# A change to a kernel

A Trainium2 kernel in Tile for eight cores. Each change is traced through the code before it is run; then its result is given, and at the end why.

## The inputs

From the reference program:

~~~python
kernel_name = 'mk_adj_preln_d4_adj_r2_6e7de7'
~~~

The reference program's inputs, by name, type and shape, before any split over the cores:

~~~text
x: bfloat16 [1354, 256]
adj: bfloat16 [1354, 1354]
L0_gnn_t: bfloat16 [1]
L0_gnn_weight: bfloat16 [256, 256]
L1_gnn_W1: bfloat16 [256, 64]
L1_gnn_W2: bfloat16 [64, 64]
L1_gnn_W3: bfloat16 [256, 64]
L1_gnn_U1: bfloat16 [2, 256, 256]
L1_gnn_U2: bfloat16 [2, 256, 256]
L1_gnn_U3: bfloat16 [2, 256, 256]
L1_gnn_gamma: bfloat16 [256]
L1_gnn_beta: bfloat16 [256]
L2_gnn_Wq: bfloat16 [256, 2048]
L2_gnn_Wk: bfloat16 [256, 2048]
L2_gnn_Wv: bfloat16 [256, 2048]
L2_gnn_Wout: bfloat16 [2048, 256]
L3_gnn_W_sa: bfloat16 [256, 256]
L3_gnn_a_sa: bfloat16 [1, 512]
L3_gnn_W_gcnb: bfloat16 [256, 256]
L3_gnn_b_gcnb: bfloat16 [256]
L3_gnn_Wa: bfloat16 [1, 512]
L3_gnn_ba: bfloat16 [1]
L3_gnn_Wb: bfloat16 [1, 512]
L3_gnn_bb: bfloat16 [1]
~~~

## The kernel

This version passes the check below.

~~~python
from concourse import bass, mybir
BF = mybir.dt.bfloat16
F32 = mybir.dt.float32
I16 = mybir.dt.int16
A = mybir.AluOpType
ACT = mybir.ActivationFunctionType
AX = mybir.AxisListType
GROUPS = [list(range(8))]
N, D, H, W, B = 1354, 256, 88, 176, 11
NS = 8 * W
PADQ, PADV = 72, 16
MID = 2.0 ** -6
PARTS = [(0, 60), (60, 60), (120, 56)]
STARTS = [168 * c + (c + 1) // 4 for c in range(8)]
def input_shard_spec():
    return {}
def kernel(tc, ins, outs):
    nc = tc.nc
    pid = nc.partition_id()
    row0 = pid * 168 + (pid + 1) // 4
    off = pid * 10 - ((pid + 1) // 4) * 8
    V, S, G = nc.vector, nc.scalar, nc.gpsimd
    def order(i, after, cls="NoSync"):
        tc.add_manual_dep(i.ins, after.ins.name, mybir.DependencyInfo(getattr(mybir.DependencyClass, cls), mybir.DependencyReason.DATA), reason="placement")
    class T:
        last = None
        @classmethod
        def keep(cls, i):
            if cls.last is not None:
                order(i, cls.last)
            cls.last = i
            return i
        @classmethod
        def matmul(cls, *a, **k):
            return cls.keep(nc.tensor.matmul(*a, **k))
        @classmethod
        def transpose(cls, *a, **k):
            return cls.keep(nc.tensor.transpose(*a, **k))
    stack = []
    def enter(cm):
        stack.append(cm)
        return cm.__enter__()
    def leave():
        stack.pop().__exit__(None, None, None)
    sb = enter(tc.sbuf_pool(name="sb", bufs=1))
    wk = enter(tc.sbuf_pool(name="wk", bufs=2))
    dr = enter(tc.tile_pool(name="dr", bufs=1, space=bass.MemoryType.DRAM))
    p1 = enter(tc.tile_pool(name="p1", bufs=1, reuse_waits="tile"))
    ps = enter(tc.psum_pool(name="psA", bufs=1))
    mbufs = 3
    def bank(dt=F32, tag="m", bufs=None):
        bufs = bufs or mbufs
        return ps.tile([128, 512 if dt == F32 else 1024], dt, name=tag + ("b" if dt == BF else ""), tag=tag, bufs=bufs)
    adj = ins["adj"]
    xo = sb.tile([H, 2, D], BF, name="xo")
    nc.sync.dma_start(out=xo[:], in_=ins["x"][bass.ds(row0, W), :].rearrange("(h p) d -> p h d", h=2))
    adjc = p1.tile([H, 2, N], BF, name="adjc")
    nc.sync.dma_start(out=adjc[:], in_=adj[bass.ds(row0, W), :].rearrange("(h p) c -> p h c", h=2))
    w0 = p1.tile([128, 2, D], BF, name="w0")
    nc.sync.dma_start(out=w0[:], in_=ins["L0_gnn_weight"].rearrange("(k p) c -> p k c", p=128))
    tsb = p1.tile([128, 1], BF, name="tsb")
    nc.sync.dma_start(out=tsb[:], in_=ins["L0_gnn_t"][:].partition_broadcast(128))
    w1 = p1.tile([128, 2, 64], BF, name="w1")
    w3 = p1.tile([128, 2, 64], BF, name="w3")
    w2 = p1.tile([64, 64], BF, name="w2")
    nc.sync.dma_start(out=w1[:], in_=ins["L1_gnn_W1"].rearrange("(k p) c -> p k c", p=128))
    nc.sync.dma_start(out=w3[:], in_=ins["L1_gnn_W3"].rearrange("(k p) c -> p k c", p=128))
    nc.sync.dma_start(out=w2[:], in_=ins["L1_gnn_W2"][:, :])
    bulk = []
    def load(dst, src):
        bulk.append(nc.sync.dma_start(out=dst, in_=src))
    us = [p1.tile([128, 2, 2, D], BF, name="u" + nm) for nm in ("U1", "U2", "U3")]
    gam = p1.tile([H, D], BF, name="gam")
    bet = p1.tile([H, D], BF, name="bet")
    acol = p1.tile([128, 11, W], BF, name="acol")
    wq = sb.tile([128, 2, 2048], BF, name="wq")
    wkk = sb.tile([128, 2, 2048], BF, name="wkk")
    wv = sb.tile([128, 2, 2048], BF, name="wv")
    wout = sb.tile([128, 16, D], BF, name="wout")
    adjf = sb.tile([128, 11, N], BF, name="adjf")
    wsa = sb.tile([128, 2, D], BF, name="wsa")
    asa = sb.tile([128, 2, 2], BF, name="asa")
    wg = sb.tile([128, 2, D + 2], BF, name="wg")
    wab2 = sb.tile([128, 2, 2], BF, name="wab2")
    bab = sb.tile([H, 2], BF, name="bab")
    bgb = sb.tile([H, D], BF, name="bgb")
    def bulk_loads():
        load(acol[:, 0:10, :], adj[0:1280, bass.ds(row0, W)].rearrange("(t p) c -> p t c", p=128))
        load(acol[0:74, 10, :], adj[1280:1354, bass.ds(row0, W)])
        for u, nm in zip(us, ("U1", "U2", "U3")):
            load(u[:], ins["L1_gnn_" + nm].rearrange("s (k p) c -> p s k c", p=128))
        load(adjf[:, 0:5, :], adj[0:640, :].rearrange("(t p) c -> p t c", p=128))
        load(adjf[:, 5:10, :], adj[640:1280, :].rearrange("(t p) c -> p t c", p=128))
        load(adjf[0:74, 10, :], adj[1280:1354, :])
        load(gam[:], ins["L1_gnn_gamma"][:].partition_broadcast(H))
        load(bet[:], ins["L1_gnn_beta"][:].partition_broadcast(H))
        load(wkk[:], ins["L2_gnn_Wk"].rearrange("(k p) c -> p k c", p=128))
        load(wq[:], ins["L2_gnn_Wq"].rearrange("(k p) c -> p k c", p=128))
        load(wv[:], ins["L2_gnn_Wv"].rearrange("(k p) c -> p k c", p=128))
        load(wout[:], ins["L2_gnn_Wout"].rearrange("(k p) c -> p k c", p=128))
        load(wsa[:], ins["L3_gnn_W_sa"].rearrange("(k p) c -> p k c", p=128))
        for lr in range(2):
            for k in range(2):
                load(asa[:, k, lr:lr + 1], ins["L3_gnn_a_sa"][0:1, 256 * lr + 128 * k:256 * lr + 128 * k + 128].rearrange("o p -> p o"))
        load(wg[:, :, 0:D], ins["L3_gnn_W_gcnb"].rearrange("(k p) c -> p k c", p=128))
        for j, nm in enumerate(("L3_gnn_Wa", "L3_gnn_Wb")):
            for k in range(2):
                load(wg[:, k, D + j:D + j + 1], ins[nm][0:1, 128 * k:128 * k + 128].rearrange("o p -> p o"))
                load(wab2[:, k, j:j + 1], ins[nm][0:1, 256 + 128 * k:256 + 128 * k + 128].rearrange("o p -> p o"))
        load(bab[:, 0:1], ins["L3_gnn_ba"][:].partition_broadcast(H))
        load(bab[:, 1:2], ins["L3_gnn_bb"][:].partition_broadcast(H))
        load(bgb[:], ins["L3_gnn_b_gcnb"][:].partition_broadcast(H))
    zero = sb.tile([128, 512], BF, name="zero")
    V.memset(zero[:], 0.0)
    half = sb.tile([128, 2], F32, name="half")
    V.memset(half[:], -0.5)
    idf = sb.tile([128, 128], F32, name="idf")
    V.memset(idf[:], 0.0)
    G.affine_select(out=idf[:], in_=idf[:], compare_op=A.not_equal, fill=1.0, base=0, pattern=[[-1, 128]], channel_multiplier=1)
    idb = sb.tile([128, 128], BF, name="idb")
    ones = sb.tile([128, 128], BF, name="ones")
    xall = [p1.tile([128, B, D + 2], BF, name=f"xall{s}") for s in range(2)]
    ktall = [p1.tile([67, NS], BF, name=f"ktall{s}") for s in range(2)]
    qt = [p1.tile([67, W], BF, name=f"qt{s}") for s in range(2)]
    ET = p1.tile([128, B, 188], BF, name="ET")
    idx = p1.tile([128, 2, 64], BF, name="idx")
    mk = [p1.tile([128, B, n + 4], BF, name=f"mk{g}") for g, (_, n) in enumerate(PARTS)]
    hml = p1.tile([H, 2, 3], BF, name="hml")
    bits = p1.tile([128, 11, 128], BF, name="bits")
    dgs = [p1.tile([128, 64], BF, name=f"dg{g}") for g in range(3)]
    offd = p1.tile([128, 68], BF, name="offd")
    def later_constants():
        def mset(ap, v):
            order(V.memset(ap, v), ln0)
        order(V.tensor_copy(idb[:], idf[:]), ln0)
        for s in range(2):
            mset(xall[s][:, :, D:D + 1], 1.0)
            mset(qt[s][64:67, :], 0.0)
            mset(qt[s][64:65, :], 1.0)
        mset(ones[:], 1.0)
        mset(offd[:], 0.0)
        mset(ET[:, :, W:], 0.0)
        for g in range(3):
            mset(dgs[g][:], 0.0)
        for j, gw in enumerate((60, 56)):
            order(V.tensor_copy(idx[:, j, :], idf[:, 0:64]), ln0)
            mset(idx[:, j, gw:64], 0.0)
        for g, (_, gw) in enumerate(PARTS):
            mset(mk[g][:, :, gw:gw + 4], 1.0)
        mset(hml[:], 1.0)
        for m in range(11):
            mset(bits[:, m, :], 2.0 ** (m - 1))
        V.tensor_scalar(offd[0:64, 0:64], idf[0:64, 0:64], 32768.0, -32768.0, op0=A.mult, op1=A.add)
    for s in range(2):
        G.memset(ktall[s][64:67, :], 1.0)
        G.memset(ktall[s][64:65, :], 0.0)
        for h, R0, n in ((1, 0, 2), (1, 3, 3)):
            c0 = 704 + H * R0 + 80
            G.memset(ktall[s][64:65, 704:NS].rearrange("p (r c) -> p r c", r=8)[:, R0:R0 + n, 80:H], -30000.0)
        for R in (2, 6):
            G.memset(ktall[s][64:65, 704 + H * R + 81:704 + H * R + H], -30000.0)
    def warm(n, cols=512):
        p = bank()
        for _ in range(n):
            T.matmul(p[:, 0:cols], lhsT=zero[:, 0:128], rhs=zero[:, 0:cols], start=True, stop=True)
    def broadcasts(*trip):
        with tc.collective(replica_groups=GROUPS, shared_outs=[t[0] for t in trip], sems=len(trip)) as cc:
            for sem, (dst, src, pat) in zip(cc.sems, trip):
                n = cc.remote_dma_broadcast_einops(dst, src, remote_sem=sem, repeat=pat, **({"sizes": {"b": B}} if "(a b)" in pat else {"sizes": {"h": 2}} if "(h c)" in pat else {}))
                cc.wait_inc(sem, n, acquire=[dst])
    def rows(dst, src):
        return [(dst[64 * h:64 * h + 64], src[:, h, :], "R (a b) d -> S (R a) b d") for h in range(2)]
    def stats(src):
        bs = wk.tile([H, 2, 6], F32, name="bs")
        mv = wk.tile([H, 2, 2], F32, name="mv")
        ve = wk.tile([H, 2], F32, name="ve")
        rs = wk.tile([H, 2], F32, name="rs")
        for h in range(2):
            V.bn_stats(out=bs[:, h, :], in_=src[:, h, :])
        for h in range(2):
            V.bn_aggr(out=mv[:, h, :], in_=bs[:, h, :])
        V.tensor_scalar(ve[:], mv[:, :, 1], 1e-5, None, op0=A.add)
        G.tensor_tensor(rs[:], ve[:], half[0:H, :], op=A.pow)
        return mv, rs
    def ln_relu(src, dst, f32=None):
        mv, rs = stats(src)
        c = wk.tile([H, 2, D], F32, name="lnt")
        for h in range(2):
            V.tensor_scalar(c[:, h, :], src[:, h, :], mv[:, h, 0:1], 0.0, op0=A.subtract, op1=A.max)
        t = f32[:] if f32 is not None else dst
        i = V.tensor_scalar(t[:, 0, :], c[:, 0, :], rs[:, 0:1], None, op0=A.mult)
        S.activation(t[:, 1, :], c[:, 1, :], ACT.Copy, scale=rs[:, 1:2])
        if f32 is not None:
            i = V.tensor_copy(dst[:, 0, :], t[:, 0, :])
            S.copy(dst[:, 1, :], t[:, 1, :])
        return i
    def transpose_rows(src, dst, dt=BF, idn=None, evac=None, p=None, p2=None):
        nk = dst.shape[1]
        p = p or bank(dt)
        pv = p[:, 0:nk * W].rearrange("p (k h r) -> p k h r", k=nk, h=2)
        for h in range(2):
            for k in range(nk):
                i = T.transpose(pv[:, k, h, :], src[:, h, 128 * k:128 * k + 128], (idn or idb)[0:H, 0:H])
        (evac or V.tensor_copy)(dst, p[:, 0:nk * W].rearrange("p (k r) -> p k r", k=nk))
    warm(14)
    h0 = p1.tile([H, 2, D], BF, name="h0")
    ln0 = ln_relu(xo, h0[:])
    xfball = p1.tile([128, B, 2 * D], BF, name="xfball")
    h0all = xfball[:].rearrange("p b d -> p (b d)")[:, 0:B * D].rearrange("p (b d) -> p b d", b=B)
    broadcasts(*rows(h0all, h0))
    later_constants()
    adjw = p1.tile([H, 2, 2, 8, H], BF, name="adjw")
    V.memset(adjw[:, :, 1, 0:7, 80:H], 0.0)
    for k in range(2):
        n = 80 if k else H
        V.tensor_copy(adjw[:, :, k, 0:3, 0:n], adjc[:, :, 0:504].rearrange("p h (r i) -> p h r i", r=3)[:, :, :, H * k:H * k + n])
        V.tensor_copy(adjw[:, :, k, 3:7, 0:n], adjc[:, :, 505:1177].rearrange("p h (r i) -> p h r i", r=4)[:, :, :, H * k:H * k + n])
        V.tensor_copy(adjw[:, :, k, 7, :], adjc[:, :, 1178 + H * k:1266 + H * k])
    V.tensor_copy(adjw[:, :, 1, 2, 80:81], adjc[:, :, 504:505])
    V.tensor_copy(adjw[:, :, 1, 6, 80:81], adjc[:, :, 1177:1178])
    adjT = sb.tile([128, B, W], BF, name="adjT")
    for g in range(3):
        nb = min(4, B - 4 * g)
        p = bank(BF)
        for q in range(nb):
            for h in range(2):
                T.transpose(p[:, W * q + H * h:W * q + H * h + H], adjw[:, h, :, :, :].rearrange("p k r i -> p (k r i)")[:, 4 * g + q::B], idb[0:H, 0:H])
        (S.copy if g == 1 else V.tensor_copy)(adjT[:, 4 * g:4 * g + nb, :].rearrange("p b r -> p (b r)"), p[:, 0:W * nb])
    tsf = p1.tile([128, 2], F32, name="tsf")
    V.tensor_copy(tsf[:, 0:1], tsb[:])
    V.tensor_scalar(tsf[:, 1:2], tsf[:, 0:1], -1.0, 1.0, op0=A.mult, op1=A.add)
    h0T = p1.tile([128, 2, W], BF, name="h0T")
    transpose_rows(h0, h0T[:], evac=lambda o, i: V.tensor_scalar(o, i, tsf[:, 1:2], None, op0=A.mult))
    w1T = p1.tile([64, 2, 128], BF, name="w1T")
    p = bank(BF)
    for k in range(2):
        T.transpose(p[0:64, 128 * k:128 * k + 128], w1[:, k, :], idb[:])
    S.copy(w1T[:].rearrange("p a b -> p (a b)"), p[0:64, 0:256])
    w12 = p1.tile([128, 2, 64], BF, name="w12")
    p = bank()
    for k in range(2):
        T.matmul(p[:, 64 * k:64 * k + 64], lhsT=w1T[:, k, :], rhs=w2[:], start=True, stop=True)
    S.copy(w12[:].rearrange("p a b -> p (a b)"), p[:, 0:128])
    warm(6)
    aggT = p1.tile([128, 2, W], BF, name="aggT")
    p = bank()
    for dch in range(2):
        for b in range(B):
            T.matmul(p[:, W * dch:W * dch + W], lhsT=h0all[:, b, 128 * dch:128 * dch + 128], rhs=adjT[:, b, :], start=b == 0, stop=b == B - 1)
    V.scalar_tensor_tensor(aggT[:], p[:, 0:2 * W].rearrange("p (k r) -> p k r", k=2), tsf[:, 0:1], h0T[:], op0=A.mult, op1=A.add)
    x1 = sb.tile([H, 2, D], F32, name="x1")
    p = bank()
    for h in range(2):
        for k in range(2):
            T.matmul(p[0:H, D * h:D * h + D], lhsT=aggT[:, k, H * h:H * h + H], rhs=w0[:, k, :], start=k == 0, stop=k == 1)
    V.tensor_tensor(x1[:].rearrange("p h d -> p (h d)"), p[0:H, :], xo[:].rearrange("p h d -> p (h d)"), op=A.add)
    warm(9)
    own = [p1.tile([H, 2, D], BF, name=f"xa{s}") for s in range(3)]
    ln_relu(x1, own[0][:])
    xfb = [p1.tile([H, 2, 2 * D], BF, name=f"xfb{s}") for s in range(2)]
    rfb = p1.tile([H, 2, 2], F32, name="rfb")
    zp = None
    Em = p1.tile([128, B, W], BF, name="Em")
    thr = [p1.tile([128, n], BF, name=f"thr{g}") for g, (_, n) in enumerate(PARTS)]
    first = None
    def z_terms(lhs, u, s, n0, nn):
        for h in range(2):
            for k in range(2):
                yield T.matmul(zp[h][0:H, 0:D], lhsT=lhs[:, k, H * h:H * h + H], rhs=u[:, s, k, :], start=n0 + k == 0, stop=n0 + k == nn - 1)
    mbs = p1.tile([128, 17, 677], BF, name="mbs")
    def piece(k):
        t, c0 = k // 2, 677 * (k % 2)
        n = min(128, N - 128 * t)
        return adjf[0:n, t, c0:c0 + 677], mbs[0:n, k - 5 if k > 4 else 0, :]
    def bias_mask(eng, k, after=None):
        src, m = piece(k)
        i = eng.tensor_scalar(m, src, 0.0, -262144.0, op0=A.is_equal, op1=A.mult)
        if after is not None:
            order(i, after, "Sync")
        return i
    def bias_add(k, after=None):
        src, m = piece(k)
        i = G.tensor_tensor(src, src, m, op=A.add)
        if after is not None:
            order(i, after, "Sync")
    gp = [None, None]
    product = None
    def start_product(s):
        nonlocal product
        src = xall[0] if s == 0 else xfball
        nd = D + 1 if s == 0 else 2 * D
        for h in range(2):
            gp[h] = bank(tag=f"q{h}", bufs=1)
        def gen():
            for h in range(2):
                for b in range(B):
                    T.matmul(gp[h][0:H, 0:nd], lhsT=adjT[:, b, H * h:H * h + H], rhs=src[:, b, 0:nd], start=b == 0, stop=b == B - 1)
                    yield
        product = gen()
    def beside(n):
        for _ in range(n):
            next(product, None)
    for s in range(2):
        xT = p1.tile([128, 2, W], BF, name=f"xT{s}")
        if s:
            beside(2)
        transpose_rows(own[s], xT[:])
        if s:
            beside(2)
        p = bank()
        for k in range(2):
            T.matmul(p[0:64, 0:W], lhsT=w3[:, k, :], rhs=xT[:, k, :], start=k == 0, stop=k == 1)
        kown = p1.tile([64, W], BF, name=f"kown{s}")
        kc = V.tensor_copy(kown[:], p[0:64, 0:W])
        if s:
            for k in range(13, 22):
                order(bias_mask(V, k), kc)
        broadcasts((ktall[s][0:64, :].rearrange("p (h r c) -> p h r c", h=2, r=8), kown[:], "R p (h c) -> S p h R c"), *rows(xall[s][:, :, 0:D], own[s]))
        p = bank()
        for k in range(2):
            T.matmul(p[0:64, 0:W], lhsT=w12[:, k, :], rhs=xT[:, k, :], start=k == 0, stop=k == 1)
        S.copy(qt[s][0:64, :], p[0:64, 0:W])
        nm3 = p1.tile([H, 2, 3], F32, name=f"nm3{s}")
        nmx = p1.tile([H, 2], F32, name=f"nmx{s}")
        p = None
        if s:
            beside(6)
        else:
            warm(4)
            start_product(0)
        for h in range(2):
            for c in range(3):
                c1 = min(NS, 512 * c + 512)
                L = bank()
                T.matmul(L[0:H, 0:c1 - 512 * c], lhsT=qt[s][:, H * h:H * h + H], rhs=ktall[s][:, 512 * c:c1], start=True, stop=True)
                r = V.tensor_reduce(nm3[:, h, c:c + 1], L[0:H, 0:c1 - 512 * c], axis=AX.X, op=A.max)
                first = first or r
                if 3 * h + c > 2:
                    beside(2 if s else 3)
            V.tensor_reduce(nmx[:, h:h + 1], nm3[:, h, :], axis=AX.X, op=A.max, negate=True)
            V.tensor_copy(hml[:, h, 1:2], nmx[:, h:h + 1])
            V.tensor_tensor(hml[:, h, 2:3], nmx[:, h:h + 1], hml[:, h, 1:2], op=A.subtract)
        beside(22)
        for h in range(2):
            p = bank(tag="q2", bufs=1)
            T.matmul(p[64:67, 0:H], lhsT=hml[:, h, :], rhs=idb[0:H, 0:H], start=True, stop=True)
            qrow = V.tensor_copy(qt[s][64:67, H * h:H * h + H], p[64:67, 0:H])
        if s == 0:
            bulk_loads()
            for i in bulk:
                tc.add_manual_dep(i.ins, first.ins.name, mybir.DependencyInfo(mybir.DependencyClass.Sync, mybir.DependencyReason.DATA), reason="bulk loads after the first gathers")
        dm = bank(tag="q2", bufs=1)
        for g in range(6):
            nb = min(2, B - 2 * g)
            p = bank()
            if g:
                T.matmul(dm[:, 0:256], lhsT=zero[:, 0:128], rhs=zero[:, 0:256], start=True, stop=True)
            for q in range(nb):
                T.matmul(p[:, W * q:W * q + W], lhsT=ktall[s][:, 2 * g + q::B], rhs=qt[s][:], start=True, stop=True)
            lastexp = S.activation(ET[:, 2 * g:2 * g + nb, 0:W], p[:, 0:W * nb].rearrange("p (b r) -> p b r", b=nb), ACT.Exp)
        goal = p1.tile([64, 3], F32, name=f"goal{s}")
        def total(g):
            gw = PARTS[g][1]
            seq("v", V.tensor_scalar(goal[0:gw, g:g + 1], fb[g][0:gw, gw:gw + 1], -0.9, None, op0=A.mult))
        n = D if s == 0 else 2 * D
        ys = []
        for h in range(2):
            y = wk.tile([H, 2 * D + 2], F32, name="y")
            i = V.tensor_tensor(y[:, 0:n], gp[h][0:H, 0:n], own[0][:, h, :] if s == 0 else xfb[0][:, h, :], op=A.add)
            order(i, qrow)
            if s == 0:
                order(V.tensor_copy(rfb[:, h, 0:1], gp[h][0:H, D:D + 1]), qrow)
            ys.append(y)
        def scaled(s=s, ys=ys, lastexp=lastexp):
            for h in range(2):
                for q in range(2):
                    i = G.tensor_scalar(xfb[s][:, h, D * q:D * q + D], ys[h][:, 0:D] if s == 0 else ys[h][:, D * q:D * q + D], rfb[:, h, q:q + 1], None, op0=A.mult)
                    order(i, lastexp)
        if s == 0:
            zp = [bank(tag=f"z{h}", bufs=1) for h in range(2)]
        else:
            scaled()
        dummy = bank()
        def u_products(s=s, xT=xT):
            if s:
                yield from z_terms(xT[:], us[2], 0, 4, 12)
            else:
                p = bank()
                for h in range(2):
                    for t in range(11):
                        kk = min(128, N - 128 * t)
                        T.matmul(p[0:H, 64 * h:64 * h + 64], lhsT=acol[0:kk, t, H * h:H * h + H], rhs=ones[0:kk, 0:64], start=t == 0, stop=t == 10)
                    yield 1
                V.tensor_copy(rfb[:, :, 1], p[0:H, 0:128:64])
                V.tensor_scalar(rfb[:], rfb[:], 1.0, 1e-12, op0=A.add, op1=A.max)
                V.reciprocal(rfb[:], rfb[:])
                scaled()
                broadcasts(*rows(xfball, xfb[0]))
                for _ in range(10):
                    yield None
            fT = p1.tile([128, 4, W], BF, name=f"fT{s}")
            p = bank(BF)
            pv = p[:, 0:4 * W].rearrange("p (k h r) -> p k h r", k=4, h=2)
            for h in range(2):
                for k in range(4):
                    T.transpose(pv[:, k, h, :], xfb[s][:, h, 128 * k:128 * k + 128], idb[0:H, 0:H])
                yield 1
                S.copy(fT[:, :, H * h:H * h + H], pv[:, :, h, :])
            for _ in range(3):
                yield None
            for q in range(2):
                yield from z_terms(fT[:, 2 * q:2 * q + 2, :], us[q], s, (6 if s else 0) + 2 * q, 12)
            while True:
                yield None
        products = u_products()
        chain = {}
        def seq(eng, i):
            if eng in chain:
                order(i, chain[eng])
            chain[eng] = i
            return i
        def above(g):
            g0, gw = PARTS[g]
            return seq("v", V.tensor_tensor(mk[g][:, :, 0:gw], ET[:, :, g0:g0 + gw], thr[g][:].unsqueeze(1).to_broadcast([128, B, gw]), op=A.is_gt))
        def mass(g):
            gw = PARTS[g][1]
            return fb[g][0:gw, 0:gw]
        def masses(g, b0, b1):
            g0, gw = PARTS[g]
            for b in range(b0, b1):
                T.matmul(fb[g][0:68, 0:gw + 2], lhsT=ET[:, b, g0:g0 + 68], rhs=mk[g][:, b, 0:gw + 2], start=False, stop=b == B - 1)
        def decide(g):
            gw = PARTS[g][1]
            return seq("a", S.activation(dgs[g][0:gw, 0:gw], mass(g), ACT.Sign, bias=goal[0:gw, g:g + 1]))
        def add_bit(g, m):
            gw = PARTS[g][1]
            T.matmul(fb[g][:, 256:256 + gw], lhsT=bits[:, m, :], rhs=dgs[g][:, 0:gw], start=True, stop=True)
        def update(g, m):
            gw = PARTS[g][1]
            ti = thr[g][:].bitcast(I16)
            seq("v", V.scalar_tensor_tensor(ti, fb[g][:, 256:256 + gw], (gw - 1) * 2.0 ** (m - 1) - (0 if m else 0.5), ti, op0=A.add, op1=A.add))
        for g in range(3):
            V.memset(thr[g][:], MID)
        fb = [bank(tag=f"q{g}", bufs=1) for g in range(3)]
        for g in range(3):
            above(g)
        steps = [(g, m) for m in range(10, -1, -1) for g in range(3)]
        for j in range(len(steps) + 1):
            prev = steps[j - 1] if j else None
            if j < len(steps):
                g, m = steps[j]
                T.matmul(fb[g][0:68, 0:PARTS[g][1] + 2], lhsT=offd[:], rhs=idx[:, g // 2, 0:PARTS[g][1] + 2], start=True, stop=False)
                masses(g, 0, B)
            if prev:
                add_bit(*prev)
            if j < 3:
                total(g)
            if prev:
                update(*prev)
            if j < len(steps):
                dec = decide(g)
            if next(products) is None:
                nd = 320 if m > 8 else 192
                T.matmul(dummy[:, 0:nd], lhsT=zero[:, 0:128], rhs=zero[:, 0:nd], start=True, stop=True)
            if prev:
                pg, pm = prev
                above(pg)
                if s == 0 and pg == 1 and pm % 2:
                    bias_mask(G, 4 - pm // 2, dec)
                    bias_add(4 - pm // 2)
                if s and pg == 1 and pm > 1:
                    for k in range(5 + 2 * (10 - pm), min(22, 7 + 2 * (10 - pm))):
                        bias_add(k, dec)
                if pm == 0:
                    g0, gw = PARTS[pg]
                    seq("v", V.tensor_tensor(Em[:, :, g0:g0 + gw], mk[pg][:, :, 0:gw], ET[:, :, g0:g0 + gw], op=A.mult))
        for _ in range(4):
            T.matmul(dummy[:, 384:512], lhsT=zero[:, 0:128], rhs=zero[:, 0:128], start=True, stop=True)
        if s == 0:
            for k in range(5, 13):
                seq("v", bias_mask(V, k))
        for h in range(2):
            p = bank()
            for b in range(B):
                T.matmul(p[0:H, 0:D + 1], lhsT=Em[:, b, H * h:H * h + H], rhs=xall[s][:, b, 0:D + 1], start=b == 0, stop=b == B - 1)
            if h and s == 0:
                start_product(1)
                beside(1)
            rc = wk.tile([H, 1], F32, name="rc")
            V.reciprocal(rc[:], p[0:H, D:D + 1])
            if h:
                lastact = S.activation(own[s + 1][:, h, :], p[0:H, 0:D], ACT.Copy, scale=rc[:])
            else:
                V.tensor_scalar(own[s + 1][:, h, :], p[0:H, 0:D], rc[:], None, op0=A.mult)
    aT = p1.tile([128, 2, W], BF, name="aT")
    transpose_rows(own[2], aT[:])
    list(z_terms(aT[:], us[2], 1, 10, 12))
    wsaT = sb.tile([128, 2, D], BF, name="wsaT")
    p = bank(BF)
    for ko in range(2):
        for kd in range(2):
            T.transpose(p[:, 256 * ko + 128 * kd:256 * ko + 128 * kd + 128], wsa[:, kd, 128 * ko:128 * ko + 128], idb[:])
    order(S.copy(wsaT[:].rearrange("p a b -> p (a b)"), p[:, 0:512]), lastact)
    warm(10)
    vecs = sb.tile([128, 2, 4], F32, name="vecs")
    p = bank()
    for kd in range(2):
        for ko in range(2):
            T.matmul(p[:, 2 * kd:2 * kd + 2], lhsT=wsaT[:, ko, 128 * kd:128 * kd + 128], rhs=asa[:, ko, :], start=ko == 0, stop=ko == 1)
    order(S.copy(vecs[:, :, 0:2], p[:, 0:4].rearrange("p (a b) -> p a b", a=2)), lastact)
    order(S.copy(vecs[:, :, 2:4], wab2[:]), lastact)
    warm(16)
    slrep = sb.tile([128, 2, 128], F32, name="slrep")
    onesf = sb.tile([128, 128], F32, name="onesf")
    G.memset(onesf[:], 1.0)
    for k in range(2):
        S.activation(slrep[:, k, :], onesf[:], ACT.Copy, scale=vecs[:, k, 0:1])
    y1 = p1.tile([H, 2, D], F32, name="y1")
    yg = p1.tile([H, 2, D], F32, name="yg")
    for h in range(2):
        V.tensor_tensor(y1[:, h, :], zp[h][0:H, 0:D], own[0][:, h, :], op=A.add)
    mv, rs = stats(y1)
    x2 = sb.tile([H, 2, D], F32, name="x2")
    xb = p1.tile([H, 2, D], F32, name="xb")
    order(G.tensor_tensor(xb[:], x1[:], bet[:].unsqueeze(1).to_broadcast([H, 2, D]), op=A.add), chain["v"], "Sync")
    for h in range(2):
        V.scalar_tensor_tensor(yg[:, h, :], y1[:, h, :], mv[:, h, 0:1], gam[:], op0=A.subtract, op1=A.mult)
    for h in range(2):
        V.scalar_tensor_tensor(x2[:, h, :], yg[:, h, :], rs[:, h:h + 1], xb[:, h, :], op0=A.mult, op1=A.add)
    leave()
    leave()
    p2 = enter(tc.tile_pool(name="p2", bufs=1, reuse_waits="tile"))
    ps = enter(tc.psum_pool(name="psB", bufs=1))
    mbufs = 8
    h2 = p2.tile([H, 2, D], BF, name="h2")
    ln_relu(x2, h2[:])
    h2T = p2.tile([128, 2, W], BF, name="h2T")
    transpose_rows(h2, h2T[:])
    qT = p2.tile([128, 2, 1496], BF, name="qT")
    kT = p2.tile([128, 2, 1496], BF, name="kT")
    vloc = p2.tile([H, 2, 2048], BF, name="vloc")
    def project(dst, w, sc):
        for j, (dch, c0) in enumerate((a, b) for a in range(2) for b in range(0, 8, 2)):
            p = bank()
            for ci in range(2):
                col = (c0 + ci) * 256 + 128 * dch
                for k in range(2):
                    T.matmul(p[:, W * ci:W * ci + W], lhsT=w[:, k, col:col + 128], rhs=h2T[:, k, :], start=k == 0, stop=k == 1)
            o = dst[:, dch, bass.ds(PADQ - off, NS)].rearrange("p (r c) -> p c r", c=8)[:, c0:c0 + 2, :]
            i = p[:, 0:2 * W].rearrange("p (c r) -> p c r", c=2)
            if j % 2:
                V.tensor_scalar(o, i, sc, None, op0=A.mult)
            else:
                S.activation(o, i, ACT.Copy, scale=sc)
    project(kT, wkk, 1.0)
    for h in range(2):
        for c in range(4):
            p = bank()
            for k in range(2):
                T.matmul(p[0:H, :], lhsT=h2T[:, k, H * h:H * h + H], rhs=wv[:, k, 512 * c:512 * c + 512], start=k == 0, stop=k == 1)
            (V.tensor_copy if c % 2 else S.copy)(vloc[:, h, 512 * c:512 * c + 512], p[0:H, :])
    project(qT, wq, 1.0 / 32)
    vd = dr.tile([PADV + NS + 64, D], BF, name="vd")
    nc.sync.dma_start(out=vd[PADV:PADV + NS, :].rearrange("(h p c) d -> p h (c d)", h=2, p=H), in_=vloc[:])
    vt = p2.tile([128, 11, D], BF, name="vt")
    nc.sync.dma_start(out=vt[:, 0:10, :], in_=vd[bass.ds(off + PADV, 1280), :].rearrange("(t p) d -> p t d", p=128))
    nc.sync.dma_start(out=vt[0:74, 10, :], in_=vd[bass.ds(off + PADV + 1280, 74), :])
    leave()
    ps = enter(tc.psum_pool(name="psC", bufs=1))
    a2a = p2.tile([128, 8, 2, W], BF, name="a2a")
    rmx = p2.tile([128, 11], F32, name="rmx")
    rsm = p2.tile([128, 11], F32, name="rsm")
    turn = {}
    def seq(eng, i):
        if eng in turn:
            order(i, turn[eng])
        turn[eng] = i
        return i
    def spin(n):
        o = ps.tile([128, 512], F32, name="Od", tag="O", bufs=2)
        for _ in range(n):
            T.matmul(o[:], lhsT=zero[:, 0:128], rhs=zero[:], start=True, stop=True)
    def av(t, n, AT):
        o = ps.tile([128, 2, 128], F32, name="O", tag="O", bufs=2)
        for dch in range(2):
            for k in range(11):
                kk = min(128, N - 128 * k)
                T.matmul(o[:, dch, 0:n], lhsT=vt[0:kk, k, 128 * dch:128 * dch + 128], rhs=AT[0:kk, k, 0:n], start=k == 0, stop=k == 10)
        return t, n, o
    def put(t, n, o):
        for c in range(8):
            lo, hi = max(STARTS[c], 128 * t), min(STARTS[c] + W, 128 * t + n)
            if lo < hi:
                i = seq("v", V.tensor_copy(a2a[:, c, :, lo - STARTS[c]:hi - STARTS[c]], o[:, :, lo - 128 * t:hi - 128 * t]))
        return i
    def qk(t):
        n = min(128, N - 128 * t)
        L = ps.tile([128, 1536], F32, name="LB", tag="L")
        for c0 in range(0, N, 512):
            c1 = min(N, c0 + 512)
            for k in range(2):
                T.matmul(L[0:n, c0:c1], lhsT=qT[:, k, PADQ + 128 * t:PADQ + 128 * t + n], rhs=kT[:, k, PADQ + c0:PADQ + c1], start=k == 0, stop=k == 1)
        return L
    es = {}
    def exps(t, L):
        n = min(128, N - 128 * t)
        lb = p2.tile([128, N], F32, name="lb", bufs=2)
        seq("v", V.tensor_tensor_reduce(lb[0:n, :], L[0:n, 0:N], adjf[0:n, t, :], 2.0, -3e38, op0=A.add, op1=A.max, accum_out=rmx[0:n, t:t + 1]))
        nm = wk.tile([128, 1], F32, name="nm")
        seq("v", V.tensor_scalar(nm[0:n, :], rmx[0:n, t:t + 1], -1.0, None, op0=A.mult))
        es[t] = p2.tile([128, N], BF, name="e", bufs=3)
        seq("a", S.activation(es[t][0:n, :], lb[0:n, :], ACT.Exp, bias=nm[0:n, :], scale=1.0, accum_out=rsm[0:n, t:t + 1]))
    def normalized(t):
        n = min(128, N - 128 * t)
        sc = wk.tile([128, 1], F32, name="sc")
        seq("v", V.reciprocal(sc[0:n, :], rsm[0:n, t:t + 1]))
        seq("v", V.scalar_tensor_tensor(sc[0:n, :], rmx[0:n, t:t + 1], -2e5, sc[0:n, :], op0=A.is_gt, op1=A.mult))
        en = p2.tile([128, N], BF, name="en", bufs=2)
        seq("v", V.tensor_scalar(en[0:n, :], es[t][0:n, :], sc[0:n, :], None, op0=A.mult))
        return en
    def transposed(t, en):
        n = min(128, N - 128 * t)
        AT = p2.tile([128, 11, 128], BF, name="AT", bufs=2)
        for g in range(2):
            nb = 7 if g == 0 else 4
            p = ps.tile([128, 1024], BF, name="tp", tag="T", bufs=3)
            for q in range(nb):
                k = 7 * g + q
                kk = min(128, N - 128 * k)
                T.transpose(p[0:kk, 128 * q:128 * q + n], en[0:n, 128 * k:128 * k + kk], idb[0:n, 0:n])
            pv = p[:].rearrange("p (t r) -> p t r", t=8)
            if g == 0:
                seq("a", S.copy(AT[:, 0:7, 0:n], pv[:, 0:7, 0:n]))
            else:
                seq("a", S.copy(AT[:, 7:10, 0:n], pv[:, 0:3, 0:n]))
                seq("a", S.copy(AT[0:74, 10, 0:n], pv[0:74, 3, 0:n]))
        return t, n, AT
    exps(0, qk(0))
    spin(6)
    exps(1, qk(1))
    spin(6)
    pend = evac = None
    for t in range(11):
        en = normalized(t)
        if evac:
            put(*evac)
            evac = None
        L = qk(t + 2) if t < 9 else None
        if t == 10:
            evac = av(*pend)
            pend = transposed(t, en)
            put(*evac)
            break
        now = transposed(t, en)
        if L is not None:
            exps(t + 2, L)
        if pend:
            evac = av(*pend)
        pend = now
    lastev = put(*av(*pend))
    leave()
    hall = p2.tile([128, 8, 2, W], BF, name="hall")
    with tc.collective(replica_groups=GROUPS, shared_outs=[hall[:]], sems=1) as cc:
        (recv,) = cc.sems
        n = cc.remote_dma_broadcast_einops(hall[:].rearrange("p s k r -> p s (k r)"), a2a[:].rearrange("p s k r -> p s (k r)"), remote_sem=recv, rearrange="R p S f -> S p R f")
        cc.wait_inc(recv, n, acquire=[hall[:]])
    ps = enter(tc.psum_pool(name="psD", bufs=1))
    mbufs = 8
    m01 = sb.tile([128, B, W], BF, name="m01")
    order(V.tensor_scalar(m01[:], adjT[:], 0.0, None, op0=A.not_equal), lastev)
    warm(9)
    x3 = sb.tile([H, 2, D], F32, name="x3")
    for h in range(2):
        p = bank()
        for k in range(16):
            T.matmul(p[0:H, 0:D], lhsT=hall[:, k // 2, k % 2, H * h:H * h + H], rhs=wout[:, k, :], start=k == 0, stop=k == 15)
        V.tensor_tensor(x3[:, h, :], p[0:H, 0:D], x2[:, h, :], op=A.add)
    leave()
    leave()
    p3 = enter(tc.tile_pool(name="p3", bufs=1, reuse_waits="tile"))
    ps = enter(tc.psum_pool(name="psE", bufs=1))
    warm(9)
    h3f = p3.tile([H, 2, D], F32, name="h3f")
    g3w = p3.tile([H, 2, D // 2 + 1], F32, name="g3w")
    g3 = g3w[:].bitcast(BF)
    ln_relu(x3, g3[:, :, 0:D], f32=h3f)
    h3T = p3.tile([128, 2, W], F32, name="h3T")
    transpose_rows(h3f, h3T[:], dt=F32, idn=idf)
    own4 = p3.tile([H, 2, 4], F32, name="own4")
    p = bank()
    for h in range(2):
        for k in range(2):
            T.matmul(p[0:H, 4 * h:4 * h + 4], lhsT=h3T[:, k, H * h:H * h + H], rhs=vecs[:, k, :], start=k == 0, stop=k == 1)
    V.tensor_copy(g3w[:, :, D // 2:], p[0:H, 0:8].rearrange("p (a b) -> p a b", a=2)[:, :, 1:2])
    V.tensor_copy(own4[:], p[0:H, 0:8].rearrange("p (a b) -> p a b", a=2))
    g3wall = p3.tile([128, B, D // 2 + 1], F32, name="g3wall")
    g3all = g3wall[:].bitcast(BF)
    broadcasts(*rows(g3wall, g3w))
    slB = p3.tile([128, W], F32, name="slB")
    p = bank()
    for k in range(2):
        T.matmul(p[:, 0:W], lhsT=slrep[:, k, :], rhs=h3T[:, k, :], start=k == 0, stop=k == 1)
    S.copy(slB[:], p[:, 0:W])
    warm(10)
    xh = p3.tile([H, 2, D], F32, name="xh")
    G.tensor_scalar(xh[:], x3[:], 0.5, None, op0=A.add)
    bsum = p3.tile([H, 2, 2], F32, name="bsum")
    V.tensor_tensor(bsum[:], own4[:, :, 2:4], bab[:].unsqueeze(1).to_broadcast([H, 2, 2]), op=A.add)
    pj = bank()
    for dch in range(2):
        for b in range(B):
            T.matmul(pj[:, W * dch:W * dch + W], lhsT=g3all[:, b, 128 * dch:128 * dch + 128], rhs=adjT[:, b, :], start=b == 0, stop=b == B - 1)
    jT = p3.tile([128, 2, W], BF, name="jT")
    S.copy(jT[:], pj[:, 0:2 * W].rearrange("p (k r) -> p k r", k=2))
    ea = p3.tile([128, B, W], BF, name="ea")
    scr = p3.tile([128, B, W], F32, name="scr")
    eb = p3.tile([128, B, W], BF, name="eb")
    spans = ((0, 4), (4, 8), (8, 11))
    for b in range(8, 11):
        S.activation(scr[:, b, :], slB[:], ACT.Identity, bias=g3wall[:, b, D // 2:D // 2 + 1])
    for b0, b1 in spans:
        nb = b1 - b0
        sc_ = scr[:, b0:b1, :]
        if b0 < 8:
            V.tensor_tensor(sc_, slB[:].unsqueeze(1).to_broadcast([128, nb, W]), g3wall[:, b0:b1, D // 2].unsqueeze(2).to_broadcast([128, nb, W]), op=A.add)
        V.scalar_tensor_tensor(sc_, sc_, 0.01, sc_, op0=A.mult, op1=A.max)
        S.activation(eb[:, b0:b1, :], sc_, ACT.Exp, scale=-1.0)
    for b0, b1 in spans:
        V.tensor_tensor(ea[:, b0:b1, :], eb[:, b0:b1, :], m01[:, b0:b1, :], op=A.mult)
    pbs = []
    for h in range(2):
        pb = bank()
        for k in range(2):
            T.matmul(pb[0:H, 0:D + 2], lhsT=jT[:, k, H * h:H * h + H], rhs=wg[:, k, :], start=k == 0, stop=k == 1)
        pbs.append(pb)
    pe = [bank(), bank()]
    pes = bank()
    for i, (b0, b1) in enumerate(spans):
        if i:
            warm(2)
        for b in range(b0, b1):
            for dch in range(2):
                T.matmul(pe[dch][:, 0:W], lhsT=g3all[:, b, 128 * dch:128 * dch + 128], rhs=ea[:, b, :], start=b == 0, stop=b == B - 1)
    for h in range(2):
        for b in range(B):
            T.matmul(pes[0:H, 64 * h:64 * h + 64], lhsT=ea[:, b, H * h:H * h + H], rhs=ones[:, 0:64], start=b == 0, stop=b == B - 1)
    zbs, ats = [], []
    for h in range(2):
        at = p3.tile([H, 2], F32, name=f"at{h}")
        V.tensor_tensor(at[:], pbs[h][0:H, D:D + 2], bsum[:, h, :], op=A.add)
        S.activation(at[:], at[:], ACT.Tanh, scale=0.5)
        V.tensor_scalar(at[:], at[:], 0.5, 0.5, op0=A.mult, op1=A.add)
        zb = p3.tile([H, D], F32, name=f"zb{h}")
        V.tensor_tensor(zb[:], pbs[h][0:H, 0:D], bgb[:], op=A.add)
        S.activation(zb[:], zb[:], ACT.Copy, scale=at[:, 1:2])
        zbs.append(zb)
        ats.append(at)
    eT = p3.tile([128, 2, W], BF, name="eT")
    V.tensor_copy(eT[:, 0, :], pe[0][:, 0:W])
    S.copy(eT[:, 1, :], pe[1][:, 0:W])
    esr = p3.tile([H, 2], F32, name="esr")
    V.tensor_scalar(esr[:], pes[0:H, 0:128:64], 1e-5, None, op0=A.add)
    V.reciprocal(esr[:], esr[:])
    ob = p3.tile([H, 2, D], BF, name="ob")
    for h in range(2):
        V.tensor_tensor(ats[h][:, 0:1], ats[h][:, 0:1], esr[:, h:h + 1], op=A.mult)
    for h in range(2):
        pa = bank()
        for k in range(2):
            T.matmul(pa[0:H, 0:D], lhsT=eT[:, k, H * h:H * h + H], rhs=wsa[:, k, :], start=k == 0, stop=k == 1)
        V.scalar_tensor_tensor(zbs[h][:], pa[0:H, 0:D], ats[h][:, 0:1], zbs[h][:], op0=A.mult, op1=A.add)
        S.activation(zbs[h][:], zbs[h][:], ACT.Tanh, scale=0.5)
        V.scalar_tensor_tensor(ob[:, h, :], zbs[h][:], 0.5, xh[:, h, :], op0=A.mult, op1=A.add)
    oall = p3.tile([H, 2, 8, D], BF, name="oall")
    broadcasts(*[(oall[:, h], ob[:, h, :], "R p d -> S p R d") for h in range(2)])
    leave()
    out = outs[0]
    for h in range(2):
        n = 80 if h else H
        eng = (nc.sync, nc.scalar)
        for k, (R0, R1) in enumerate(((0, 3), (3, 7))):
            o = out[STARTS[R0]:STARTS[R0] + 168 * (R1 - R0), :].rearrange("(r i) d -> i r d", r=R1 - R0)
            eng[k].dma_start(out=o[H * h:H * h + n], in_=oall[0:n, h, R0:R1, :])
        eng[h].dma_start(out=out[1178 + H * h:1266 + H * h, :], in_=oall[:, h, 7, :])
    nc.sync.dma_start(out=out[504:505, :], in_=oall[80:81, 1, 2, :])
    nc.scalar.dma_start(out=out[1177:1178, :], in_=oall[80:81, 1, 6, :])
    while stack:
        leave()
~~~

## The check

Each version is built for the chip and then run in the instruction-level simulator with its race detector on. The run must end, and the outputs must be finite and agree with the reference within bounds. A version can fail by a data race, a semaphore race, a deadlock, NaN or inf, wrong values, a read of memory that it has not written, or a refusal by the build. The simulator fills memory that was never written with NaN and refuses most reads of bytes that still belong to an earlier tile. Tile gives a tile its slot at its first write; tiles of one tag take their slots in the order in which the code first writes them, while other ready work may be reordered; a deadlock over slots is found when the kernel is built. The race detector takes semaphore waits and drains, with what follows from them, as order. Queue order serves between TensorE's matmuls and transposes, except in the row-tile case below; on another engine it does not order a compute instruction's write after an earlier compute instruction's read, whatever the distance. It also counts as data races, when nothing orders them, two engines on one PSUM bank and 32-partition quadrant, reads included; two matmuls from different row tiles of one tiling mode into one bank and quadrant; and two Pool instructions in which different Q7 cores both read or both write the same 16 partitions, the cores being counted from each operand's start partition. A wait on an engine's compute instruction covers its earlier compute instructions. Most reads of SBUF or PSUM bytes last written under another tensor's name are refused, padding included.

## Change 1, to the kernel above

~~~diff
--- before.py
+++ after.py
@@ -125,7 +125,7 @@
     ET = p1.tile([128, B, 188], BF, name="ET")
     idx = p1.tile([128, 2, 64], BF, name="idx")
     mk = [p1.tile([128, B, n + 4], BF, name=f"mk{g}") for g, (_, n) in enumerate(PARTS)]
-    hml = p1.tile([H, 2, 3], BF, name="hml")
+    hml = p1.tile([H, 2, 67], BF, name="hml")
     bits = p1.tile([128, 11, 128], BF, name="bits")
     dgs = [p1.tile([128, 64], BF, name=f"dg{g}") for g in range(3)]
     offd = p1.tile([128, 68], BF, name="offd")
@@ -147,7 +147,8 @@
             mset(idx[:, j, gw:64], 0.0)
         for g, (_, gw) in enumerate(PARTS):
             mset(mk[g][:, :, gw:gw + 4], 1.0)
-        mset(hml[:], 1.0)
+        mset(hml[:, :, 0:64], 0.0)
+        mset(hml[:, :, 64:67], 1.0)
         for m in range(11):
             mset(bits[:, m, :], 2.0 ** (m - 1))
         V.tensor_scalar(offd[0:64, 0:64], idf[0:64, 0:64], 32768.0, -32768.0, op0=A.mult, op1=A.add)
@@ -294,7 +295,10 @@
         def gen():
             for h in range(2):
                 for b in range(B):
-                    T.matmul(gp[h][0:H, 0:nd], lhsT=adjT[:, b, H * h:H * h + H], rhs=src[:, b, 0:nd], start=b == 0, stop=b == B - 1)
+                    T.matmul(gp[h][0:H, 0:nd], lhsT=adjT[:, b, H * h:H * h + H], rhs=src[:, b, 0:nd], start=b == 0, stop=s == 0 and b == B - 1)
+                    yield
+                if s:
+                    T.matmul(gp[h][0:H, 0:nd], lhsT=idb[0:H, 0:H], rhs=xfb[0][:, h, :], start=False, stop=True)
                     yield
         product = gen()
     def beside(n):
@@ -322,64 +326,78 @@
         S.copy(qt[s][0:64, :], p[0:64, 0:W])
         nm3 = p1.tile([H, 2, 3], F32, name=f"nm3{s}")
         nmx = p1.tile([H, 2], F32, name=f"nmx{s}")
-        p = None
+        chain = {}
+        def seq(eng, i):
+            if eng in chain:
+                order(i, chain[eng])
+            chain[eng] = i
+            return i
+        for g in range(3):
+            V.memset(thr[g][:], MID)
         if s:
             beside(6)
         else:
             warm(4)
             start_product(0)
+        def negmax(h):
+            seq("v", V.tensor_reduce(nmx[:, h:h + 1], nm3[:, h, :], axis=AX.X, op=A.max, negate=True))
+            seq("v", V.tensor_copy(hml[:, h, 65:66], nmx[:, h:h + 1]))
+            return seq("v", V.tensor_tensor(hml[:, h, 66:67], nmx[:, h:h + 1], hml[:, h, 65:66], op=A.subtract))
+        def maxrow(h):
+            p = bank(tag="q2", bufs=1)
+            T.matmul(p[0:67, 0:H], lhsT=hml[:, h, :], rhs=idb[0:H, 0:H], start=True, stop=True)
+            seq("v", V.tensor_copy(qt[s][64:67, H * h:H * h + H], p[64:67, 0:H]))
+        def exps(g):
+            g0, gw = PARTS[g]
+            for b0, b1 in ((0, 8), (8, B)):
+                p = bank()
+                for b in range(b0, b1):
+                    T.matmul(p[:, gw * (b - b0):gw * (b - b0) + gw], lhsT=ktall[s][:, b::B], rhs=qt[s][:, g0:g0 + gw], start=True, stop=True)
+                seq("a", S.activation(ET[:, b0:b1, g0:g0 + gw], p[:, 0:gw * (b1 - b0)].rearrange("p (b r) -> p b r", r=gw), ACT.Exp))
+        n = D + 1 if s == 0 else 2 * D
+        ys = []
+        def take(h):
+            if s == 0:
+                y = wk.tile([H, D + 2], F32, name="y")
+                seq("a", S.copy(y[:, 0:n], gp[h][0:H, 0:n]))
+                ys.append(y)
+            else:
+                for q in range(2):
+                    seq("a", S.activation(xfb[s][:, h, D * q:D * q + D], gp[h][0:H, D * q:D * q + D], ACT.Copy, scale=rfb[:, h, q:q + 1]))
         for h in range(2):
             for c in range(3):
                 c1 = min(NS, 512 * c + 512)
                 L = bank()
                 T.matmul(L[0:H, 0:c1 - 512 * c], lhsT=qt[s][:, H * h:H * h + H], rhs=ktall[s][:, 512 * c:c1], start=True, stop=True)
-                r = V.tensor_reduce(nm3[:, h, c:c + 1], L[0:H, 0:c1 - 512 * c], axis=AX.X, op=A.max)
+                r = seq("v", V.tensor_reduce(nm3[:, h, c:c + 1], L[0:H, 0:c1 - 512 * c], axis=AX.X, op=A.max))
                 first = first or r
-                if 3 * h + c > 2:
+                if h:
                     beside(2 if s else 3)
-            V.tensor_reduce(nmx[:, h:h + 1], nm3[:, h, :], axis=AX.X, op=A.max, negate=True)
-            V.tensor_copy(hml[:, h, 1:2], nmx[:, h:h + 1])
-            V.tensor_tensor(hml[:, h, 2:3], nmx[:, h:h + 1], hml[:, h, 1:2], op=A.subtract)
-        beside(22)
-        for h in range(2):
-            p = bank(tag="q2", bufs=1)
-            T.matmul(p[64:67, 0:H], lhsT=hml[:, h, :], rhs=idb[0:H, 0:H], start=True, stop=True)
-            qrow = V.tensor_copy(qt[s][64:67, H * h:H * h + H], p[64:67, 0:H])
+                if h and not c:
+                    maxrow(0)
+            if h == 0:
+                negmax(0)
+        beside(2)
+        take(0)
+        exps(0)
+        negmax(1)
+        beside(24)
+        take(1)
         if s == 0:
             bulk_loads()
             for i in bulk:
                 tc.add_manual_dep(i.ins, first.ins.name, mybir.DependencyInfo(mybir.DependencyClass.Sync, mybir.DependencyReason.DATA), reason="bulk loads after the first gathers")
-        dm = bank(tag="q2", bufs=1)
-        for g in range(6):
-            nb = min(2, B - 2 * g)
-            p = bank()
-            if g:
-                T.matmul(dm[:, 0:256], lhsT=zero[:, 0:128], rhs=zero[:, 0:256], start=True, stop=True)
-            for q in range(nb):
-                T.matmul(p[:, W * q:W * q + W], lhsT=ktall[s][:, 2 * g + q::B], rhs=qt[s][:], start=True, stop=True)
-            lastexp = S.activation(ET[:, 2 * g:2 * g + nb, 0:W], p[:, 0:W * nb].rearrange("p (b r) -> p b r", b=nb), ACT.Exp)
         goal = p1.tile([64, 3], F32, name=f"goal{s}")
         def total(g):
             gw = PARTS[g][1]
             seq("v", V.tensor_scalar(goal[0:gw, g:g + 1], fb[g][0:gw, gw:gw + 1], -0.9, None, op0=A.mult))
-        n = D if s == 0 else 2 * D
-        ys = []
-        for h in range(2):
-            y = wk.tile([H, 2 * D + 2], F32, name="y")
-            i = V.tensor_tensor(y[:, 0:n], gp[h][0:H, 0:n], own[0][:, h, :] if s == 0 else xfb[0][:, h, :], op=A.add)
-            order(i, qrow)
-            if s == 0:
-                order(V.tensor_copy(rfb[:, h, 0:1], gp[h][0:H, D:D + 1]), qrow)
-            ys.append(y)
-        def scaled(s=s, ys=ys, lastexp=lastexp):
+        def scaled(s=s, ys=ys):
             for h in range(2):
+                V.scalar_tensor_tensor(ys[h][:, 0:D], own[0][:, h, :], 1.0, ys[h][:, 0:D], op0=A.mult, op1=A.add)
                 for q in range(2):
-                    i = G.tensor_scalar(xfb[s][:, h, D * q:D * q + D], ys[h][:, 0:D] if s == 0 else ys[h][:, D * q:D * q + D], rfb[:, h, q:q + 1], None, op0=A.mult)
-                    order(i, lastexp)
+                    G.tensor_scalar(xfb[s][:, h, D * q:D * q + D], ys[h][:, 0:D], rfb[:, h, q:q + 1], None, op0=A.mult)
         if s == 0:
             zp = [bank(tag=f"z{h}", bufs=1) for h in range(2)]
-        else:
-            scaled()
         dummy = bank()
         def u_products(s=s, xT=xT):
             if s:
@@ -392,6 +410,8 @@
                         T.matmul(p[0:H, 64 * h:64 * h + 64], lhsT=acol[0:kk, t, H * h:H * h + H], rhs=ones[0:kk, 0:64], start=t == 0, stop=t == 10)
                     yield 1
                 V.tensor_copy(rfb[:, :, 1], p[0:H, 0:128:64])
+                for h in range(2):
+                    V.tensor_copy(rfb[:, h, 0:1], ys[h][:, D:D + 1])
                 V.tensor_scalar(rfb[:], rfb[:], 1.0, 1e-12, op0=A.add, op1=A.max)
                 V.reciprocal(rfb[:], rfb[:])
                 scaled()
@@ -413,12 +433,6 @@
             while True:
                 yield None
         products = u_products()
-        chain = {}
-        def seq(eng, i):
-            if eng in chain:
-                order(i, chain[eng])
-            chain[eng] = i
-            return i
         def above(g):
             g0, gw = PARTS[g]
             return seq("v", V.tensor_tensor(mk[g][:, :, 0:gw], ET[:, :, g0:g0 + gw], thr[g][:].unsqueeze(1).to_broadcast([128, B, gw]), op=A.is_gt))
@@ -439,14 +453,11 @@
             gw = PARTS[g][1]
             ti = thr[g][:].bitcast(I16)
             seq("v", V.scalar_tensor_tensor(ti, fb[g][:, 256:256 + gw], (gw - 1) * 2.0 ** (m - 1) - (0 if m else 0.5), ti, op0=A.add, op1=A.add))
-        for g in range(3):
-            V.memset(thr[g][:], MID)
-        fb = [bank(tag=f"q{g}", bufs=1) for g in range(3)]
-        for g in range(3):
-            above(g)
+        fb = [bank(tag=f"q{g}", bufs=1) for g in range(2)]
+        above(0)
         steps = [(g, m) for m in range(10, -1, -1) for g in range(3)]
         for j in range(len(steps) + 1):
-            prev = steps[j - 1] if j else None
+            prev = steps[j - 1] if j > 1 else None
             if j < len(steps):
                 g, m = steps[j]
                 T.matmul(fb[g][0:68, 0:PARTS[g][1] + 2], lhsT=offd[:], rhs=idx[:, g // 2, 0:PARTS[g][1] + 2], start=True, stop=False)
@@ -459,6 +470,17 @@
                 update(*prev)
             if j < len(steps):
                 dec = decide(g)
+            if j == 0:
+                maxrow(1)
+                fb.append(bank(tag="q2", bufs=1))
+                exps(1)
+                add_bit(0, 10)
+                exps(2)
+                update(0, 10)
+                above(0)
+                above(1)
+            if j == 1:
+                above(2)
             if next(products) is None:
                 nd = 320 if m > 8 else 192
                 T.matmul(dummy[:, 0:nd], lhsT=zero[:, 0:128], rhs=zero[:, 0:nd], start=True, stop=True)
~~~

### Trace

1. Hunks in order.
 - `hml` grows from `[H, 2, 3]` to `[H, 2, 67]`. Its memset splits into zeros for 0:64 and ones for 64:67.
 - `start_product` for s=1 gains a closing matmul of `idb` with `xfb[0]`, banks q0 and q1.
 - `chain` and `seq` and the `thr` memsets move up.
 - `negmax`, `maxrow`, `exps` and `take` are new. They touch tag q2, the m banks, `ET`, `y` and `xfb[1]`.
 - The old six-group ET loop, which covered all 176 columns, and the `dm` bank go.
 - `scaled` adds `own[0]` itself. The copies of the count into `rfb[:, h, 0:1]` move into `u_products`.
 - `fb` starts with two banks. The third is appended at j=0, together with `maxrow(1)`, `exps(1)`, `exps(2)`, `add_bit(0, 10)`, `update(0, 10)`, `above(0)` and `above(1)`. `prev` becomes None at j=1.

2. `hml`: does the wider matmul give the same three rows? `T.matmul(p[0:67, 0:H], lhsT=hml[:, h, :], rhs=idb[0:H, 0:H])` has K=88 and M=67. Output rows 64, 65, 66 are columns 64 (ones), 65 (rounded max) and 66 (remainder), as before at 0, 1, 2. All 67 columns are memset first. The copy reads `p[64:67]` and writes `qt[s][64:67]`, both starting at partition 64. The values agree.

3. Product counts, s=0. `start_product(0)` creates the generator. The h=1 loop pulls 3·3=9 and `beside(2)` pulls 2, which makes 11: exactly b=0..10 of h=0, the last with stop. `take(0)` then copies `gp[0][0:H, 0:257]`, and the 257 columns were all produced. `beside(24)` does the other 11 before `take(1)`.

4. Product counts, s=1. One pull happens at the end of s=0, then 2+2+6=10, then 3·2=6 and 2, for a total of 19. Half h=0 needs 12, including the identity matmul. `beside(24)` completes the 24. The identity matmul covers 512 fp32 columns, one whole bank, with start=False onto set bits, so it adds `xfb[0]`. `take` then scales by `rfb`, which s=0 left as reciprocals. This equals the old (product + xfb[0])·rfb.

5. Scaling, s=0. `y` receives 257 columns, and `rfb[:, h, 0:1]` is copied from `ys[h][:, D:D + 1]` before the add of 1 and the reciprocal. `scaled()` follows, adds `own[0]` into columns 0:D and leaves column D alone. Both `y` tiles live in the two slots of that tag, and s=1 allocates none. The GpSimd operands are all in SBUF. Values agree.

6. Could tag q2 deadlock? First writes run `maxrow(0)`, `maxrow(1)`, then `fb[2]` at j=2 through the start matmul. Each `maxrow` tile is freed by its `qt` copy. The second copy stands in the Vector chain after `total(0)`, which needs only `fb[0]`. No cycle appears. q0 is freed by `take(0)` before `fb[0]` is written, and q1 by `take(1)` before `fb[1]`.

7. The m tag has three banks. `exps` uses one tile per call half, at most 8·60=480 fp32 columns, within 512. Each is freed by its activation. `dummy` is first written only when `products` yields None, after the exps tiles and the s=0 degree tile are written. The Scalar chain runs `decide(0)`, the exps(1) and exps(2) activations, then `decide(1)`. The exps(1) matmuls need `maxrow(1)`, which is not behind any later Scalar work. This closes without a cycle.

8. The loop's control: j=0 does step (0,10), then `add_bit(0, 10)`, `update(0, 10)`, `above(0)`, `above(1)`. j=1 has prev None, so bit 10 of group 0 is not applied twice; it does masses(1), then `above(2)`. j=2 has prev (1,10) and `fb[2]` present. `total(1)` and `total(2)` run at j=1 and 2. The last trip, j=33, takes prev (2,0) as before. The order is sound.

9. Which ET columns are written when j=0 reads them? `exps(0)` writes `ET[:, b0:b1, g0:g0 + gw]` with g0=0 and gw=60, that is columns 0:60. Earlier, only `mset(ET[:, :, W:], 0.0)` wrote 176:188. The read is `lhsT=ET[:, b, g0:g0 + 68]` in `masses(0, 0, B)`, columns 0:68. Columns 60:68 belong to PARTS[1], written by `exps(1)`, and that call comes in `if j == 0:` after `masses(g, 0, B)` and `decide(g)`. Before the change the whole 176 columns were written ahead of the loop.

10. Can the scheduler save it? The read is traced before the write, so the dependency is write-after-read: the exps(1) activations wait for the matmuls. They also depend on `maxrow(1)`, and the Scalar chain places them behind `decide(0)`, which reads the result of those matmuls. On every schedule at s=0 the eleven matmuls load 8 columns per b that nothing ever wrote. At s=1 the same columns hold values from s=0, stale but finite.

11. Do the bytes matter in value? Stationary column i feeds output row i only, so NaN lands in rows 60:68 of `fb[0]`. `mass(0)` and `total(0)` read rows 0:60, and `dgs[0]` rows 60 and up keep zero. The start=True matmul with `offd` in group 0's next step overwrites them. The final numbers would stay right. The check nevertheless names a read of unwritten memory as a failure, and these are real matmul operands.

12. Neighbouring groups: `masses(1)` reads 60:128 after exps(1) and exps(2), and `masses(2)` reads 120:188 with the memset tail. Those are covered. `above(0)` reads only 0:60. `mk[0]` columns 60:62 are the memset ones. Only group 0's first step is exposed.

13. Weighing: no race, cycle or wrong index was found elsewhere. The one fault, certain on every schedule, is the first `masses(0, 0, B)` of s=0 reading `ET[:, b, 60:68]` before `exps(1)` writes it. The forecast is that the simulator reports a read of never-written memory there. A NaN report at the same matmul is the alternative form. A pass is possible only if unused rows are tolerated.

Verdict before the run: it reads memory that it has not written, or goes out of bounds (chance of passing: 12 in 100).

### Result

The version read memory that it had not written, or went out of bounds.

~~~text
concourse.bass_interp.WorkerFailure: Worker process crashed during simulation: 1 (exit code 1), 2 (exit code 1), 3 (exit code 1), 4 (exit code 1), 5 (exit code 1), 6 (exit code 1), 7 (exit code 1), 8 (exit code 1)
Worker 1 raised RuntimeError: Attempt to read data for sbuf tensor ET_163 (id: 41) accessed memory that's partially uninitialized
(The other workers' errors are in this exception's `raised`, and on stderr.)
~~~

## Trying a fix

Step 9 found it: `ET_163` is `ET`, partially uninitialized because the first `masses(0, 0, B)` takes columns 0:68 while 60:68 await `exps(1)`. A repair must give those eight columns finite bytes beforehand; a memset beside the tail's leaves the late `exps` in place.

~~~diff
--- before.py
+++ after.py
@@ -141,4 +141,5 @@
         mset(offd[:], 0.0)
         mset(ET[:, :, W:], 0.0)
+        mset(ET[:, :, 60:68], 0.0)
         for g in range(3):
             mset(dgs[g][:], 0.0)
~~~

The first group's matmuls now read exponentials in 0:60 and zeros in 60:68, whose output rows nothing uses; `exps(1)` overwrites the zeros before group 1 reads them, behind tracked dependencies. In the second round the columns hold finite old values. No tile grows. The remaining risk is a second fault in the reordered start, such as a race, that the first error hid; the recounted orders show none. Chance of passing: 85 in 100.

The patched version passed the check.

The pass confirms that columns 60:68 were the only unwritten bytes refused, and that no race lay behind them; the patched version was not run on a chip. The patch cures the read by giving the bytes a value, and costs one more Vector memset. The write of `exps(1)` still waits for group 0's first matmuls. No output depends on the value given, because the rows made from these columns are never read. Narrowing the operand and output of `masses`, and of the `offd` matmul before it, to `gw` would also mend the read, so giving the columns finite bytes is not the only repair, as the text before the run had it.

## Why change 1 failed

A matmul reads its whole stationary slice, so each byte of it must have been written, even where the resulting rows go unused. That is the check's rule on memory that was never written. In the passing kernel one loop filled all 176 columns before the threshold loop, and the tail memset covered the rest, so every 68-column slice was whole.

On a chip the result of the failing version would likely be unharmed (not run). By `lhsT.T @ rhs` stationary column i makes output row i, and `total`, `mass` and `decide` read only rows 0:60 of group 0.

The trace in hindsight. The forecast held, and by the right cause. Step 9 decided it, step 10 rightly made it certain on every schedule at s=0, and step 11 rightly confined the bad rows to 60:68. The pull counts in steps 3 and 4 (11, then 19, with 24 in all) recount correctly. The result settles the doubt in step 13: the simulator does refuse the read even though the rows go unused, as uninitialized memory and not as a NaN report. Steps 6 and 7, on slots, agree with the build having gone through, and the pass of the patched version bears out that nothing else in the change fails the check. No step rested on left-out lines.

To carry over. When one full-width fill is split into pieces issued at different times, compare each reader's whole slice, padding columns included, with the pieces written before it in the first round.
